# A change to a kernel

A Trainium2 kernel in Tile. Each change is traced through the code before it is run; then its result is given, and at the end why.

## The inputs

From the reference program:

~~~python
kernel_name = 'mk_macaron_d2_jaxref_r8_5292e3'
~~~

The reference program's inputs, by name, type and shape:

~~~text
L0_attn_x: float32 [2, 512, 512]
L0_attn_norm_w: float32 [512]
L0_attn_in_proj_w: float32 [18560, 512]
L0_attn_conv_w: float32 [10240, 4]
L0_attn_conv_b: float32 [10240]
L0_attn_dt_bias: float32 [128]
L0_attn_A_log: float32 [128]
L0_attn_Dp: float32 [128]
L0_attn_gnorm_w: float32 [8192]
L0_attn_out_proj_w: float32 [512, 8192]
L0_ffn_w1: int32 [5504, 64]
L0_ffn_s1: float32 [11008]
L0_ffn_w2: int32 [5504, 64]
L0_ffn_s2: float32 [11008]
L0_ffn_w3: int32 [5504, 64]
L0_ffn_s3: float32 [11008]
L1_attn_Wq: float32 [512, 512]
L1_attn_Wk: float32 [128, 512]
L1_attn_Wv: float32 [128, 512]
L1_attn_Wo: float32 [512, 512]
L1_ffn_Wq: float32 [64, 512]
L1_ffn_Wr: float32 [48, 64]
L1_ffn_aux_keys: float32 [128, 64]
L1_ffn_aux_values: float32 [128, 512]
L1_ffn_Wvd: float32 [32, 512]
L1_ffn_Wvu: float32 [512, 32]
L1_ffn_Wu1: float32 [128, 512]
L1_ffn_bu1: float32 [128]
L1_ffn_Wu2: float32 [1, 128]
L1_ffn_bu2: float32 [1]
L1_ffn_gate_w1: float32 []
L1_ffn_gate_bias: float32 []
L1_ffn_log_rel: float32 [128]
~~~

## The kernel

This version passes the check below. Parts that the changes do not touch are left out, as marked.

~~~python
from contextlib import ExitStack, contextmanager
import numpy as np
import concourse.bacc as bacc
import concourse.bass as bass
import concourse.tile as tile
from concourse import mybir
from concourse.bass_utils import run_bass_kernel_spmd as run_spmd
F32 = mybir.dt.float32
BF16 = mybir.dt.bfloat16
F32R = mybir.dt.float32r
I32 = mybir.dt.int32
AF = mybir.ActivationFunctionType
ALU = mybir.AluOpType
AX = mybir.AxisListType
P = 128
NB, S, D = 2, 512, 512
NT = NB * S // P
NC = S // P
# ... lines 19 to 24 left out
    tiles = [(k[4 * i : 4 * i + 4], [(n, 0, P)]) for n, k in enumerate(kinds) for i in range(2)]
# ... lines 26 to 49 left out
class Memory:
# ... lines 51 to 58 left out
        self.th, self.q, self.rq, self.at, self.wT = {}, {}, {}, {}, {}
# ... lines 60 to 84 left out
    def learn(self, b):
        nc, n, m = self.nc, self.n, self.m
        pz = self.k.ps("dd", [P, S], f"pmz{n}_{b}")
# ... lines 88 to 117 left out
    def query(self, b):
        nc, n, m = self.nc, self.n, self.m
        pq = self.k.ps("dd", [P, S], f"pmq{n}_{b}")
# ... lines 121 to 127 left out
    def route(self, b):
        nc, n, m, q = self.nc, self.n, self.m, self.q[b]
        pr = self.k.ps("dd", [P, S], f"pmr{n}_{b}")
# ... lines 131 to 137 left out
        ps = self.k.ps("y", [P, 2, NSLOT], f"psc{n}_{t}")
        nc.tensor.matmul(ps[:, 0, :], lhsT=self.rq[b][:, cs], rhs=m["rk"], start=True, stop=True)
        nc.tensor.matmul(ps[:, 1, :], lhsT=self.q[b][:, cs], rhs=m["m_keys"], start=True, stop=True)
        sc, at, rest = (
            self.pool.tile([P, NSLOT], F32, tag=x, name=f"{x}{n}_{t}", bufs=1 + (x == "at"))
            for x in ("sc", "at", "rest")
        )
        for i, (dst, size) in enumerate(((sc, RDIM), (at, BOT))):
            nc.vector.scalar_tensor_tensor(
                out=dst, in0=ps[:, i, :], scalar=1.0 / float(np.sqrt(size)), in1=m["rel"],
                op0=ALU.mult, op1=ALU.add,
            )
        top = self.pool.tile([P, 8], F32, tag="top", name=f"top{n}_{t}", bufs=2)
        nc.vector.max(out=top, in_=sc)
        nc.vector.match_replace(out=rest, in_to_replace=top, in_values=sc, imm_value=-3e38)
        nc.vector.tensor_tensor(out=rest, in0=rest, in1=sc, op=ALU.is_equal)
        nc.vector.scalar_tensor_tensor(
            out=at, in0=rest, scalar=-BIG, in1=at, op0=ALU.mult, op1=ALU.add
        )
        nc.vector.tensor_reduce(out=top[:, 0:1], in_=at, axis=AX.X, op=ALU.max, negate=True)
        nc.scalar.activation(
            at, at, AF.Exp, bias=top[:, 0:1], accum_out=self.sums[:, t : t + 1]
        )
        self.at[t] = at
    def weight(self, b, c):
        nc, n = self.nc, self.n
        if c == 0:
            self.wT[b] = self.work("wT", f"mw{n}_{b}")
        pw = self.k.ps("dd", [P, P], f"pmw{n}_{b}_{c}")
        nc.tensor.transpose(pw, self.at.pop(b * NC + c), self.k.ident)
        nc.scalar.copy(self.wT[b][:, c * P : (c + 1) * P], pw)
    def gate(self, b):
        nc, m = self.nc, self.m
        bs = slice(b * NC, (b + 1) * NC)
        g, sums = self.g[:, bs], self.sums[:, bs]
        nc.vector.tensor_scalar(
            out=g, in0=g, scalar1=1.0, scalar2=1.25, op0=ALU.add, op1=ALU.mult
        )
        nc.vector.tensor_tensor(out=g, in0=g, in1=self.u[:, bs], op=ALU.add)
        for one, two, op0, op1 in (
            (0.0, 5.0, ALU.max, ALU.min),
            (0.5, 1.0 / 1.5, ALU.subtract, ALU.mult),
            (0.0, 1.0, ALU.max, ALU.min),
        ):
            nc.vector.tensor_scalar(out=g, in0=g, scalar1=one, scalar2=two, op0=op0, op1=op1)
        nc.scalar.activation(g, g, AF.Tanh, bias=m["sc"][:, 2:3], scale=m["sc"][:, 1:2])
        nc.vector.reciprocal(sums, sums)
        nc.vector.tensor_scalar(
            out=g, in0=g, scalar1=1.0, scalar2=0.5, op0=ALU.add, op1=ALU.mult
        )
        nc.vector.scalar_tensor_tensor(
            out=g, in0=g, scalar=0.05, in1=g, op0=ALU.is_ge, op1=ALU.mult
        )
        nc.vector.scalar_tensor_tensor(
            out=g, in0=g, scalar=0.5, in1=sums, op0=ALU.mult, op1=ALU.mult
        )
    def add(self, t):
        nc = self.nc
        b, c = divmod(t, NC)
        po = self.k.ps("mm", [P, D], f"pmo{self.n}_{t}")
        nc.tensor.matmul(
            po, lhsT=self.wT[b][:, c * P : (c + 1) * P], rhs=self.m["slots"],
            start=True, stop=True,
        )
        x = self.k.x[t]
        nc.vector.scalar_tensor_tensor(
            out=x, in0=po, scalar=self.g[:, t : t + 1], in1=x, op0=ALU.mult, op1=ALU.add
        )
class Kernel:
    def __init__(self, tc, ctx, a, out):
        self.tc, self.nc, self.a, self.out = tc, tc.nc, a, out
        nc = self.nc
        self.const = ctx.enter_context(tc.tile_pool(name="const", bufs=1))
        self.xpool = ctx.enter_context(tc.tile_pool(name="xpool", bufs=1))
        self.dram = ctx.enter_context(
            tc.tile_pool(name="scratch", bufs=1, space=bass.MemoryType.DRAM)
        )
        masks = self.const.tile([P, 4, P], F32, name="masks")
        nc.sync.dma_start(out=masks, in_=a["masks"])
        self.ident = masks[:, 0, :]
        self.upper = masks[:, 1, :]
        self.below = masks[:, 2, :]
        self.ones = masks[:, 3, :]
        self.eps = self.const.tile([P, 2], F32, name="eps")
        nc.vector.memset(self.eps[:, 0:1], EPS)
        nc.vector.memset(self.eps[:, 1:2], 4.0 * EPS)
        self.npool = ctx.enter_context(tc.tile_pool(name="npool", bufs=1))
# ... lines 225 to 231 stand in the diff
            self.nc.sync.dma_start(out=self.x[t], in_=self.a["x"][t * P : (t + 1) * P, :])
    @contextmanager
    def ssm_const(self):
        with (
            self.tc.tile_pool(name="ssm_const", bufs=1) as pool,
            self.tc.tile_pool(name="early", bufs=1) as self.early,
        ):
            self.sc = pool
            self.small = pool.tile([P, 80 * 5 + 2 * NPT + KD], F32, name="small")
            self.later = pool.tile([P, S], F32, name="later")
            self.bias = pool.tile([P, 2, NH], F32, name="bias")
            yield
    @contextmanager
    def weights(self, name, w, w2):
        with (
            self.tc.tile_pool(name=f"w_{name}", bufs=w) as self.wpool,
            self.tc.tile_pool(name=f"w2_{name}", bufs=w2) as self.w2pool,
        ):
            yield
    @contextmanager
    def banks(self, name, **tags):
        with ExitStack() as ctx:
            self.psum = {
                tag: ctx.enter_context(
                    self.tc.tile_pool(name=f"{name}_{tag}", bufs=n, space=bass.MemoryType.PSUM)
                )
                for tag, n in tags.items()
            }
            yield
    def ps(self, tag, shape, name):
        if tag not in self.psum:
            tag = "s"
        return self.psum[tag].tile(shape, F32, tag=tag, name=name)
    def w(self, src, name):
        t = self.wpool.tile([P, KD, P], F32, tag="w", name=name)
        self.nc.sync.dma_start(out=t, in_=src)
        return t
    def w2(self, src, name):
        t = self.w2pool.tile([P, D], F32, tag="w2", name=name)
        self.nc.sync.dma_start(out=t, in_=src)
        return t
    def norm_parts(self, tag, each=None, gain=None, lazy=False):
        nc, pool = self.nc, self.npool
        mv = pool.tile([P, NT, 2], F32, tag="mv", name=f"mv_{tag}", bufs=2)
        rstd = pool.tile([P, NT], F32, tag="rstd", name=f"rstd_{tag}", bufs=2)
        new = lambda b: self.xpool.tile([P, KD, S], F32, tag=f"hT{b}", name=f"hT{b}_{tag}")
        hT = [None if lazy else new(b) for b in range(NB)]
        done = {}
        self.norm_values = mv, rstd
        def stats(t):
            st = pool.tile([P, 6], F32, tag="bnst", name=f"bnst_{tag}{t}", bufs=3)
            nc.vector.bn_stats(out=st, in_=self.x[t])
            nc.vector.bn_aggr(out=mv[:, t, :], in_=st)
        def root(t, to):
            nc.scalar.activation(
                rstd[:, t:to], mv[:, t:to, 1], AF.Sqrt, bias=self.eps[:, 0:1]
            )
        def centre(t):
            r = rstd[:, t : t + 1]
            h = pool.tile([P, D], F32, tag="h", name=f"h_{tag}{t}", bufs=3)
            nc.vector.tensor_scalar(
                out=h, in0=self.x[t], scalar1=mv[:, t, 0:1], scalar2=r,
                op0=ALU.subtract, op1=ALU.mult,
            )
            done[t] = h if each is None else each(t, h)
        def start(t):
            stats(t)
            root(t, t + 1)
            r = rstd[:, t : t + 1]
            nc.vector.reciprocal(r, r)
            centre(t)
        def over(t, to):
            nc.vector.reciprocal(rstd[:, t:to], rstd[:, t:to])
        self.norm_steps = stats, root, over, centre
        def turn(t, bank="tr"):
            h = done.pop(t)
            pt = self.ps(bank, [P, KD, P], f"hps_{tag}{t}")
            for k in range(KD):
                nc.tensor.transpose(pt[:, k, :], h[:, k * P : (k + 1) * P], self.ident)
            c = t % NC
# ... lines 312 to 316 left out
            else:
                nc.vector.tensor_tensor(
                    out=dst, in0=pt, in1=gain.unsqueeze(2).to_broadcast([P, KD, P]), op=ALU.mult
# ... lines 320 to 377 left out
        hT, _, turn = self.norm_parts(f"f{n}")
        return hT, self.norm_steps, turn
    def ffn(self, n, then=None, during=None):
# ... lines 381 to 441 left out
        def begin(ht):
            w1, w3, s, u = ws[ht]
            g = act[ht]
            x, r2, r7 = st[ht] = tuple(
                self.ps(tag, [P, S], f"f{tag}{n}_{ht}") for tag in ("mm", "dd", "y")
# ... lines 447 to 475 left out
        with tc.tile_pool(name=f"ffn{n}", bufs=2) as pool, self.in_order():
# ... lines 477 to 488 left out
            hT, steps, turn = self.normed or self.ffn_norm(n)
            stats, root, over, centre = steps
            self.normed = None
# ... lines 492 to 505 left out
            p0 = banks(0, "mm" if first else "y", "dd" if first else "y")
# ... lines 507 to 527 left out
            p1 = banks(1, "mm", "dd")
# ... lines 529 to 578 left out
    def ssm(self, hT, start, turn):
        tc, nc = self.tc, self.nc
        self.hT, self.start, self.turn = hT, start, turn
        with ExitStack() as ctx:
            self.sp = ctx.enter_context(tc.tile_pool(name="ssm", bufs=1))
            ctx.enter_context(self.banks("psum_s", tr=1, po=4, dd=1, mm=1, y=1))
# ... lines 585 to 613 left out
    def dt_z(self, b):
# ... lines 615 to 623 left out
        nc.vector.tensor_tensor(
            out=z[:, bs, :], in0=pz, in1=self.bias[:, 0:1, :].to_broadcast([P, NC, NH]), op=ALU.add
# ... lines 626 to 653 left out
    def a_dt(self, b):
# ... lines 655 to 661 left out
        nc.vector.scalar_tensor_tensor(
            out=e, in0=dt, scalar=-1.0, in1=self.bias[:, 1:2, :].to_broadcast([P, NC, NH]),
# ... lines 664 to 688 left out
    def ssm_setup(self, t, ht, hT):
        nc = self.nc
        if (t, ht) == (NC + 1, 1):
# ... lines 692 to 708 left out
            self.group_b(0, 0, late, "dd")
            self.group_c(0, 0, late, "dd")
# ... lines 711 to 721 left out
        elif (t, ht) == (NC + 3, 4):
            self.decay(0, "whole", "y")
            self.decay(0, "dt_end", "dd")
# ... lines 725 to 794 left out
    def group_cb(self, g, b, tag="tr"):
# ... lines 796 to 803 left out
        nc.vector.tensor_tensor(
            out=sh["CB"], in0=pc, in1=self.upper.unsqueeze(1).to_broadcast([P, NC, P]),
# ... lines 806 to 822 left out
    def times_c(self, cur):
# ... lines 824 to 828 left out
        self.nc.gpsimd.tensor_tensor(
            out=cur.Cs, in0=sh["CT"][:, P:].unsqueeze(1).to_broadcast([P, 2, S - P]),
# ... lines 831 to 840 left out
    def period(self, n):
        nc, sp, a = self.nc, self.sp, self.a
        at = lambda i: self.steps[i] if 0 <= i < len(self.steps) else None
        cur, p1, p2 = at(n), at(n - 1), at(n - 2)
        late = []
        if p1 is not None:
# ... lines 847 to 852 left out
            nc.vector.tensor_tensor(
                out=hc.rearrange(split, h=2), in0=p1.pt.rearrange(split, h=2),
                in1=dt.unsqueeze(3).to_broadcast([P, NC, 2, HP]), op=ALU.mult,
# ... lines 856 to 865 left out
        if cur is not None:
# ... lines 867 to 870 left out
            p = self.project(self.gw[OT_HID + cur.ct], b, f"cp_h{cur.n}", "dd")
# ... lines 872 to 892 left out
        if n == len(self.steps):
            self.gather(p2)
            hT, (stats, root, over, centre), turn = self.normed
# ... lines 896 to 1015 left out
        elif n == len(self.steps) + 1:
            self.normed[2](2, "dd")
            self.normed[2](3, "mm")
        elif n >= len(self.steps) - NC:
            if n == len(self.steps) - NC:
                self.normed = self.ffn_norm(1)
            self.normed[1][0](n - len(self.steps) + NC)
# ... lines 1023 to 1067 left out
        m["slots"] = pool.tile([P, D], F32, name="m_slots")
        nc.scalar.copy(m["slots"], p)
    def memory(self, n, then=None):
        nc, m = self.nc, self.m
        with self.tc.tile_pool(name=f"mem{n}", bufs=1) as pool:
# ... lines 1073 to 1099 left out
            for b in range(NB):
# ... lines 1101 to 1137 left out
                for c in range(NC):
                    t = b * NC + c
                    cs = slice(c * P, (c + 1) * P)
                    ps = self.ps("dd", [P, 2, NSLOT], f"psc{n}_{t}")
                    nc.tensor.matmul(ps[:, 0, :], lhsT=rq[:, cs], rhs=m["rk"], start=True, stop=True)
                    nc.tensor.matmul(
                        ps[:, 1, :], lhsT=q[:, cs], rhs=m["m_keys"], start=True, stop=True
                    )
                    sc, at = (
                        pool.tile([P, NSLOT], F32, tag=f"{x}", name=f"{x}{n}_{t}", bufs=2)
                        for x in ("sc", "at")
                    )
                    for i, (dst, size) in enumerate(((sc, RDIM), (at, BOT))):
                        nc.vector.scalar_tensor_tensor(
                            out=dst, in0=ps[:, i, :], scalar=1.0 / float(np.sqrt(size)),
                            in1=m["rel"], op0=ALU.mult, op1=ALU.add,
                        )
                    top = pool.tile([P, 8], F32, tag="top", name=f"top{n}_{t}", bufs=2)
                    rest = pool.tile([P, NSLOT], F32, tag="rest", name=f"rest{n}_{t}", bufs=2)
                    nc.vector.max(out=top, in_=sc)
                    nc.vector.match_replace(
                        out=rest, in_to_replace=top, in_values=sc, imm_value=-3e38
                    )
                    nc.vector.tensor_tensor(out=rest, in0=rest, in1=sc, op=ALU.is_equal)
                    nc.vector.scalar_tensor_tensor(
                        out=at, in0=rest, scalar=-BIG, in1=at, op0=ALU.mult, op1=ALU.add
                    )
                    nc.vector.tensor_reduce(
                        out=top[:, 0:1], in_=at, axis=AX.X, op=ALU.max, negate=True
                    )
                    nc.scalar.activation(
                        at, at, AF.Exp, bias=top[:, 0:1], accum_out=sums[:, t : t + 1]
                    )
                    nc.tensor.transpose(pw[:, c, :], at, self.ident)
                w = pool.tile([P, NC, P], F32, tag="wT", name=f"wT{n}_{b}", bufs=2)
                nc.scalar.copy(w, pw)
                wT.append(w)
            g = pool.tile([P, NT], F32, name=f"gate{n}")
            nc.scalar.activation(g, learned, AF.Tanh, bias=m["sc"][:, 0:1], scale=0.25)
            nc.vector.tensor_scalar(
                out=g, in0=g, scalar1=1.0, scalar2=1.25, op0=ALU.add, op1=ALU.mult
            )
            nc.vector.tensor_tensor(out=g, in0=g, in1=u, op=ALU.add)
            for one, two, op0, op1 in (
                (0.0, 5.0, ALU.max, ALU.min),
                (0.5, 1.0 / 1.5, ALU.subtract, ALU.mult),
                (0.0, 1.0, ALU.max, ALU.min),
            ):
                nc.vector.tensor_scalar(
                    out=g, in0=g, scalar1=one, scalar2=two, op0=op0, op1=op1
                )
            nc.scalar.activation(
                g, g, AF.Tanh, bias=m["sc"][:, 2:3], scale=m["sc"][:, 1:2]
            )
            nc.vector.tensor_scalar(
                out=g, in0=g, scalar1=1.0, scalar2=0.5, op0=ALU.add, op1=ALU.mult
            )
            nc.vector.scalar_tensor_tensor(
                out=g, in0=g, scalar=0.05, in1=g, op0=ALU.is_ge, op1=ALU.mult
            )
            nc.vector.reciprocal(sums, sums)
            nc.vector.scalar_tensor_tensor(
                out=g, in0=g, scalar=0.5, in1=sums, op0=ALU.mult, op1=ALU.mult
            )
            with self.in_order():
                if then is not None:
                    hT, _, turn = then()
                    stats, root, over, centre = self.norm_steps
                for t in range(NT):
                    b, c = divmod(t, NC)
                    po = self.ps("mm", [P, D], f"pmo{n}_{t}")
                    nc.tensor.matmul(
                        po, lhsT=wT[b][:, c, :], rhs=m["slots"], start=True, stop=True
                    )
                    nc.vector.scalar_tensor_tensor(
                        out=self.x[t], in0=po, scalar=g[:, t : t + 1], in1=self.x[t],
                        op0=ALU.mult, op1=ALU.add,
                    )
                    if then is None:
                        continue
                    stats(t)
                    if t % NC == NC - 1:
# ... lines 1220 to 1225 stand in the diff
                            centre(one)
                        for one in range(1, NC):
                            turn(one)
                if then is not None:
                    over(NC, NT)
                    for t in range(NC, NT - 1):
                        centre(t)
                    return hT, turn, centre
    def begin_last(self, pool):
        pairs = {}
        def work(tag, name):
            if tag == "wT":
                return pool.tile([P, S], F32, name=name)
            if self.tail is not None:
                return self.tail.tile([P, S], F32, name=name)
            if tag in ("acc", "q"):
                pair = self.ap.tile([P, 2, S], F32, tag="r2", name=name, bufs=2)
                pairs["th" if tag == "acc" else "rq"] = pair[:, 1, :]
                return pair[:, 0, :]
            return pairs.pop(tag)
        self.last, self.tail = Memory(self, 1, pool, work), None
    def end_last(self):
        m = self.last
        stats, root, over, centre = m.steps
        with self.in_order():
            for t in range(NC, NT):
                stats(t)
            root(NC, NT)
# ... lines 1254 to 1259 stand in the diff
        m.gelu(1)
        m.query(1)
        m.route(1)
        m.learned(1)
        m.gate(0)
        for c in range(NC):
            m.score(1, c)
            m.weight(1, c)
        for t in range(NC):
            m.add(t)
        m.gate(1)
        for t in range(NC, NT):
            m.add(t)
    def attention_setup(self, pool):
        nc, a = self.nc, self.a
        self.wv = self.w(a["a_wv"], "a_wv")
        self.ws = {t: self.w(a["a_wqk"][t], f"a_wqk{t}") for t in (4, 0, 1, 2, 3)}
        self.rope = pool.tile([P, 4, S], F32, name="rope")
        nc.sync.dma_start(out=self.rope, in_=a["rope"])
        self.future = pool.tile([P, S], F32, name="future")
        nc.sync.dma_start(out=self.future, in_=a["a_future"])
        self.spread = pool.tile([P, 7, P], F32R, name="spread")
        self.pick = pool.tile([P, 8, P], F32R, name="pick")
        nc.gpsimd.dma_start(out=self.spread, in_=a["a_spread"])
        nc.gpsimd.dma_start(out=self.pick, in_=a["a_pick"])
        self.awo = [self.w2(a["a_wo"][k], f"a_wo{k}") for k in range(KD)]
        self.mask = pool.tile([P, 2, P], BF16, name="mask")
        nc.gpsimd.tensor_copy(self.mask[:, 0, :], self.ident)
        nc.gpsimd.tensor_scalar(
            out=self.mask[:, 1, :], in0=self.below, scalar1=-BIG, scalar2=None, op0=ALU.mult
        )
        self.V = [pool.tile([P, NC, AKV, 32], F32, name=f"V{b}") for b in range(NB)]
        for v in self.V:
            nc.gpsimd.memset(v, 0.0)
            nc.gpsimd.memset(v[:, :, :, HD : HD + 1], 1.0)
        self.tops = [pool.tile([P, 4, 32], F32, name=f"top{i}") for i in range(NC)]
        for top in self.tops:
            nc.gpsimd.memset(top, 0.0)
    def attention(self, hT, *norm):
        self.hT = hT
        with self.tc.tile_pool(name="attn", bufs=1) as pool:
            self.ap = pool
            self.q2 = [pool.tile([P, NB, S], F32R, name=f"q2_{t}") for t in range(8)]
            self.k2 = [
                [pool.tile([P, NB, S], F32R, name=f"k2_{t}{i}") for i in range(2)]
                for t in range(2)
            ]
            self.mT, self.O = {}, {}
            with self.in_order():
                self.attend(*norm)
    def attend(self, turn, centre):
        units = [(0, 3), (2, 3), (0, 2), (0, 0, 1), (2, 2), (2, 0, 1)]
        self.st, self.wt, self.oT = {}, {}, {}
        first = [(0, u) for u in (4, 0, 1, 2, 3)]
        ahead = list(units)
# ... lines 1315 to 1320 stand in the diff
                self.rotated(*first[n - 2])
            p = self.ps("pq", [P, S], f"pqk_{n}") if n < len(first) else None
            rot = self.ps("pq", [P, S], f"prot_{n}") if 0 < n <= len(first) else None
            for half in range(2):
                if n < len(first):
                    self.qk(*first[n], half, p)
                if n > 3:
                    measure()
                if n < NC and half:
                    turn(NC + n, "mx")
            if n == 0:
                centre(NT - 1)
            if n == 1:
                self.project_values(0)
            if 0 < n <= len(first):
                self.rotate(*first[n - 1], rot)
            if n > 1:
                b, u = first[n - 2]
                tags = ("mx", "mx", "av", "s") if u == 4 else ("av", "s")
                for i, tag in enumerate(tags):
                    self.spread_out(b, u, i, tag)
        measure(len(ahead))
        self.turn_maxima(0, 0)
        jobs = {}
        def job(n, j, f, *args):
            jobs.setdefault((n, j), []).append((f, args))
        for t, u in ((0, 4), (2, 0), (4, 1), (6, 2), (8, 3)):
            job(t, 1, self.qk, 1, u, 0)
            job(t, 2, self.qk, 1, u, 1)
            job(t, 3, self.rotate, 1, u)
            job(t + 1, 0, self.rotated, 1, u)
            for i in range(4 if u == 4 else 2):
                n, j = divmod(4 * t + 5 + i, 4)
                job(n, j, self.spread_out, 1, u, i, "s")
        job(3, 3, self.project_values, 1)
        m = self.last
        stats, root, over, centre = m.steps
        def at(n, f, *args):
            job(*divmod(n, NC), f, *args)
        for c in range(NC):
            at(37 + 2 * c, self.out_turn, 0, c, 0, KD)
            at(38 + 2 * c, self.out_product, 0, c, 0, KD, "s")
            at(38 + 2 * c, stats, c)
            at(46 + c, centre, c)
            at(47 + c, m.turn, c)
            at(56 + 2 * c - (c == 3), m.score, 0, c)
            at(57 + 2 * c - (c == 3), m.weight, 0, c)
        at(45, root, 0, NC)
        jobs[divmod(46, NC)].insert(0, (over, (0, NC)))
        for n, f in ((51, m.learn), (52, m.query), (53, m.gelu), (54, m.route), (55, m.learned)):
            at(n, f, 0)
        for c in range(NC):
            for j, f, *tag in ((1, self.out_turn), (2, self.out_product, "mx")):
                n, j = divmod(4 * 14 + j + c, 4)
                job(n, j, f, 1, c, 0, KD - 1, *tag)
        tiles = [(b, t) for b in range(NB) for t in range(8)]
        steps = [(b, t, j) for b, t in tiles for j in range(NC)]
        order = {
            0: (units[0], "weigh", "weights", "normalise", units[1]),
            1: ("weights", units[2], "weigh", units[3]),
            2: ("weights", units[4], "weigh", units[5]),
            3: ("weights", "weigh"),
        }
        for n, (b, t, j) in enumerate(steps):
# ... lines 1385 to 1390 stand in the diff
                        self.weigh(*steps[n - 1])
                elif one == "normalise":
                    if n:
                        self.normalise(*tiles[n // NC - 1])
                elif to:
                    self.maxima(*to, *one)
            for f, args in jobs.get((n // NC, j), ()):
                f(*args)
            if j == NC - 1 and to:
                self.turn_maxima(*to)
        self.weigh(*steps[-1])
        self.normalise(*tiles[-1])
        k = KD - 1
        pt = self.ps("s", [P, NC, P], "pot_last")
        oT = self.ap.tile([P, NC, P], F32, tag="oT", name="oT_last", bufs=3)
        for c in range(NC):
            o = self.O[1][:, c].rearrange("p t d -> p (t d)")
            self.nc.tensor.transpose(pt[:, c, :], o[:, k * P :], self.ident)
# ... lines 1409 to 1414 stand in the diff
    def qk(self, b, u, half, p=None):
        nc, pool = self.nc, self.ap
        if half == 0:
            self.st[b, u] = {"p": self.ps("s", [P, S], f"pqk{u}_{b}") if p is None else p}
        st = self.st[b, u]
        ks = range(2 * half, 2 * half + 2)
        for k in ks:
            nc.tensor.matmul(
                st["p"], lhsT=self.ws[u][:, k, :], rhs=self.hT[b][:, k, :],
                start=k == 0, stop=k == KD - 1,
            )
        if half == 0:
            return
        hi, lo = (
            pool.tile([P, S], F32R, tag=x, name=f"{x}{u}_{b}", bufs=2) for x in ("hi", "lo")
        )
        self.parts(hi, lo, st["p"])
        f = 0 if u < 4 else 2
        r = pool.tile([P, 2, S], F32, tag="r2", name=f"r{u}_{b}", bufs=2)
        nc.vector.tensor_tensor(
            out=r[:, 0, :], in0=st["p"], in1=self.rope[:, f, :], op=ALU.mult
        )
        st["parts"], st["r"] = (hi, lo), r
    def rotate(self, b, u, p=None):
        nc = self.nc
        st = self.st[b, u]
        p = self.ps("s", [P, S], f"prot{u}_{b}") if p is None else p
        for i, x in enumerate(st["parts"]):
            nc.tensor.matmul(p, lhsT=self.spread[:, 0, :], rhs=x, start=i == 0, stop=i == 1)
        f = 0 if u < 4 else 2
        r = st["r"]
        nc.vector.tensor_tensor(out=r[:, 1, :], in0=p, in1=self.rope[:, f + 1, :], op=ALU.mult)
        nc.gpsimd.tensor_tensor(out=r[:, 0, :], in0=r[:, 0, :], in1=r[:, 1, :], op=ALU.add)
    def rotated(self, b, u):
        nc, pool = self.nc, self.ap
        st = self.st[b, u]
        r = st["r"]
        hi, lo = (
            pool.tile([P, S], F32R, tag="r" + x, name=f"r{x}{u}_{b}", bufs=2)
            for x in ("hi", "lo")
        )
        nc.scalar.copy(hi, r[:, 0, :])
        nc.gpsimd.tensor_tensor(out=lo, in0=r[:, 0, :], in1=hi, op=ALU.subtract)
        st["rparts"] = hi, lo
    def spread_out(self, b, u, n, tag):
        nc = self.nc
        parts = self.st[b, u]["rparts"]
        pd = self.ps(tag, [P, S], f"pd{u}_{b}_{n}")
        if u < 4:
            for i, x in enumerate(parts):
                nc.tensor.matmul(
                    pd, lhsT=self.spread[:, 1 + 2 * n + i, :], rhs=x, start=i == 0, stop=i == 1
                )
            nc.scalar.copy(self.q2[2 * u + n][:, b, :], pd)
            return
        half, i = divmod(n, 2)
        nc.tensor.matmul(pd, lhsT=self.spread[:, 5 + half, :], rhs=parts[i], start=True, stop=True)
        (nc.scalar.copy if i else nc.vector.tensor_copy)(self.k2[half][i][:, b, :], pd)
    def project_values(self, b):
        nc = self.nc
        pv = self.ps("s", [P, NC, AKV, HD], f"pv{b}")
        for c in range(NC):
            for k in range(KD):
                nc.tensor.matmul(
                    pv[:, c], lhsT=self.hT[b][:, k, c * P : (c + 1) * P], rhs=self.wv[:, k, :],
                    start=k == 0, stop=k == KD - 1,
                )
        nc.scalar.copy(self.V[b][:, :, :, :HD], pv)
    def maxima(self, b, t, first, *tiles):
        nc = self.nc
        ps = [self.ps("mx", [P, S], f"s{b}_{t}_{tiles[0]}_{first + y}") for y in range(2)]
        at, o = {}, 0
        for i in tiles:
            at[i] = slice(o, o + (i + 1) * P)
            o += (i + 1) * P
        for i in tiles:
            for y in range(2):
                rows = slice(32 * (first + y), 32 * (first + y) + 32)
                nc.tensor.matmul(
                    ps[y][:, at[i]], lhsT=self.q2[t][rows, b, i * P : (i + 1) * P],
# ... lines 1495 to 1516 left out
    def weights_of(self, b, t, j):
# ... lines 1518 to 1520 left out
        ps = [self.ps("pq", [P, 2, S], f"w{b}_{t}_{j}_{x}") for x in range(2)]
        for s in range(4):
            nc.tensor.matmul(
                ps[s // 2][:, s % 2, :P], lhsT=self.mask[:, 0, :], rhs=self.mask[:, 1, :],
# ... lines 1525 to 1557 left out
    def normalise(self, b, t):
# ... lines 1559 to 1569 left out
        nc.vector.tensor_tensor(
            out=self.O[b][:, :, t, :].rearrange("p c (s d) -> p c s d", d=HD),
            in0=pt[:, :, :, :HD],
            in1=r.unsqueeze(3).to_broadcast([P, NC, 4, HD]), op=ALU.mult,
# ... lines 1574 to 1595 left out
def body(tc, a, out):
    with ExitStack() as ctx:
        k = Kernel(tc, ctx, a, out)
        four = {"tr": 2, "mm": 2, "dd": 2, "y": 2}
# ... lines 1600 to 1605 left out
        with k.banks("psum_e", dd=2, y=2, tr=2, mm=2):
# ... lines 1607 to 1727 left out
~~~

## The check

Each version is built for the chip and then run in the instruction-level simulator with its race detector on. The run must end, and the outputs must be finite and agree with the reference within bounds. A version can fail by a data race, a semaphore race, a deadlock, NaN or inf, wrong values, a read of memory that it has not written, or a refusal by the build. The simulator fills memory that was never written with NaN and refuses most reads of bytes that still belong to an earlier tile. Tile gives a tile its slot at its first write; tiles of one tag take their slots in the order in which the code first writes them, while other ready work may be reordered; a deadlock over slots is found when the kernel is built.

## Change 1, to the kernel above

~~~diff
--- before.py
+++ after.py
@@ -225,7 +225,7 @@
         self.x = [
             self.xpool.tile([P, D], F32, name=f"x{t}", tag=f"x{t}") for t in range(NT)
         ]
-        self.normed = None
+        self.normed, self.ups = None, 0
         self.load(0)
     def load(self, b):
         for t in range(b * NC, (b + 1) * NC):
@@ -1220,6 +1220,7 @@
                         root(t + 1 - NC, t + 1)
                     if t == NC:
                         over(0, NC)
+                        self.keep_up(6, "dd")
                         for one in range(NC):
                             if one == NC - 1:
                                 turn(0)
@@ -1254,6 +1255,7 @@
             over(NC, NT)
             for t in range(NC, NT):
                 centre(t)
+                self.keep_up(2 if t > NC else 8, "y")
                 m.turn(t)
         m.spread()
         m.learn(1)
@@ -1315,6 +1317,7 @@
         def measure(n=1):
             for one in ahead[:n]:
                 self.maxima(0, 0, *one)
+                self.keep_up(2)
             del ahead[:n]
         for n in range(len(first) + 2):
             if n > 1:
@@ -1385,6 +1388,8 @@
             to = tiles[n // NC + 1] if n // NC + 1 < len(tiles) else None
             for one in order[j]:
                 if one == "weights":
+                    if j != 2:
+                        self.keep_up(1)
                     self.weights_of(b, t, j)
                 elif one == "weigh":
                     if n:
@@ -1409,6 +1414,14 @@
         self.nc.scalar.copy(oT, pt)
         for c in range(NC):
             self.out_product(1, c, k, KD, "mx", {k: oT[:, c, :]})
+    def keep_up(self, n, tag="s"):
+        p = self.ps(tag, [P, NC, P], f"up{self.ups}")
+        self.ups += 1
+        for _ in range(n):
+            self.nc.tensor.matmul(
+                p, lhsT=self.mask[:, 0, :],
+                rhs=self.mask[:, 1:2, :].to_broadcast([P, NC, P]), start=True, stop=True,
+            )
     def parts(self, hi, lo, x):
         self.nc.scalar.copy(hi, x)
         self.nc.vector.tensor_tensor(out=lo, in0=x, in1=hi, op=ALU.subtract)
~~~

### Trace

1. The hunks, in order.
 - Hunk 1: `self.normed, self.ups = None, 0` adds a Python counter and touches no memory.
 - Hunk 2: in `memory`, at `t == NC`, `self.keep_up(6, "dd")` adds one PSUM tile of tag "dd" and six matmuls.
 - Hunk 3: in `end_last`, for t = 4..7, `self.keep_up(2 if t > NC else 8, "y")` adds a tile of tag "y" and 8, 2, 2, 2 matmuls.
 - Hunk 4: in `measure`, `self.keep_up(2)` adds a tile of tag "s" after each `maxima`.
 - Hunk 5: in the main attention loop, `self.keep_up(1)` runs before `weights_of` unless j is 2, with tag "s".
 - Hunk 6: `keep_up` itself. Its tile is [P, 4, 128] F32; its operands are `self.mask[:, 0, :]` and a broadcast of `self.mask[:, 1:2, :]`.

2. Hunk 1. `self.ups` is set in `Kernel.__init__` before `self.load(0)`, and `keep_up` is a method of the same class. `name=f"up{self.ups}"` with `self.ups += 1` gives each tile its own name. Nothing else printed uses `ups`.

3. Are the operands of hunk 6 legal?
 - The stationary operand is [128, 128] BF16. The moving operand is [128, 4, 128] BF16 with a zero step in the middle dimension.
 - Partitions still come from dim 0, with one row per step, as the SBUF page of the Trainium skill demands. The repeated dimension is a later free dimension and is only read.
 - The moving size is 4 × 128 = 512, the stated maximum.
 - The output is 512 F32 = 2048 bytes per partition, exactly one bank.
 - Both inputs are BF16 and the output is fp32 in PSUM.
 - `to_broadcast` is applied to a slice `1:2` that kept its unit dimension, the same form as `self.bias[:, 0:1, :].to_broadcast([P, NC, NH])`.

4. Which values and bits result? `self.mask[:, 0, :]` is the identity and `self.mask[:, 1, :]` is `self.below` times `-BIG`, so the product is one finite term per element plus zeros.
 - Every matmul has `start=True`, so the second to eighth matmuls overwrite rather than add. No magnitude grows.
 - Nobody reads `p`, so no output depends on it.
 - Can the start clear another group's written-bits? The PSUM page of the Trainium skill says that a first matmul clears the bits of the whole bank over the quadrants written. The tile fills its whole bank and live tiles do not share a bank, so an open group in another tile keeps its bits.
 - The next tile in the slot starts after this tile is released. Its writes are ordered behind these by Tile, and PE matmuls complete in program order.

5. Who writes `self.mask` before hunk 2? Only `attention_setup` does:
 `nc.gpsimd.tensor_copy(self.mask[:, 0, :], self.ident)` and `nc.gpsimd.tensor_scalar(out=self.mask[:, 1, :], ...)`. Both halves are fully written.
 - Hunk 2 runs in `memory(n, then)`, whose return value `hT, turn, centre` matches the arguments of `attention(hT, *norm)`. So this memory precedes attention.
 - `attention_setup` is a separate method with its own `pool`, apart from the pool "attn" that `attention` opens. This permits a call before the memory. The call stands in left-out lines of `body`, so this point stays open.
 - If the setup comes first, Tile adds the GpSimd-to-PE wait for the read.

6. Hunk 2 slots. In `memory`, the earlier tiles of tag "dd" are `psc{n}_{t}`. Their readers are the two `scalar_tensor_tensor` calls in the same trip, long before the gate.
 - At t = 4 the tile takes a slot whose earlier users have all had their last access emitted.
 - The following `turn(0)` uses the default "tr", and `pmo` uses "mm". If "tr" falls back to "s", each tile there is filled and evacuated in one call.
 - The guard `if t == NC` makes it one call. The key "dd" resolves, since `psc` uses it in the same method. No cycle forms.

7. Hunk 3. Is the mask still allocated in `end_last`? `end_last` follows attention, and its work tiles may come from `self.tail`.
 - The mask belongs to the pool passed into `attention_setup`, not to "attn". That pool's end and the opening of `tail` are in left-out lines. The printed code shows no release before `end_last`; this also stays open.
 - Slots: "y" resolves, because `score` asks for "y" in the same phase (`psc{n}_{t}`), either as its own pool or as "s". The keep-up tile is closed after its 8 or 2 matmuls, and `m.turn(t)` then uses its own tile. The `score` tiles come later. No tile of the tag is printed as half written across the calls.

8. Hunk 4. Suspicion: does an "s" tile stay open across `measure`?
 - In the first phase `qk` receives `p` from "pq" (`pqk_{n}`), and `rotate` receives `prot_{n}` from "pq". Neither is "s".
 - The "s" users are `project_values(0)` at n = 1 and one `spread_out` tile per unit. Each is written and copied out within one call.
 - `measure` first acts at n = 4, at half 0 and half 1, while the two matmul halves accumulate in "pq". The keep-up tile is in another bank.
 - `for one in ahead[:n]` runs at most six times, because `ahead` has six units and each call deletes what it used. The last call, `measure(len(ahead))`, handles the remainder. The slot always has a finished predecessor.

9. Hunk 5 is the sharpest place. `qk(1, u, 0)` takes an "s" tile and half-fills it (`ks` = 0, 1). `qk(1, u, 1)` finishes it (`ks` = 2, 3). If "s" has a single slot, a keep-up tile between them would wait for a release that needs later matmuls on the same PE queue: a deadlock. The count by hand for t = 0, 2, 4, 6, 8:
 - At (t, 1), `order[1]` starts with "weights", so `keep_up(1)` runs first. The jobs of j = 1 come after the `for one in order[j]` loop, and `qk` half 0 opens the "s" tile there.
 - At (t, 2), "weights" comes with j = 2, and `if j != 2` skips the keep-up. The jobs then run `qk` half 1, which ends with `parts` and the rope multiply, the last readers.
 - At (t, 3), the keep-up takes "s" after those readers were emitted. `rotate` then takes the next tile, reads it and is done.
 
 So no keep-up lies inside the open interval.

10. Other "s" tiles in the loop:
 - `project_values` at (3, 3), and `spread_out` at (1, 1), (1, 2), (1, 3), (2, 0) for u = 4, are each complete in one call.
 - From trip 37, `m.score` and `m.weight` fill and read one tile per call.
 - `learn`, `query`, `route` and `out_turn` have left-out middles. Each takes its tile locally (`pz`, `pq`, `pr`), and the printed heads store no PSUM tile on the object.
 - The last trip, n = 63 with j = 3, issues a keep-up. After the loop `pot_last` takes "s" with no open predecessor.

11. Is the unread PSUM tile a race? Its writers are all TensorE, in program order, and no other engine touches it until the slot passes on by Tile's release. In space, no pool is added and one-bank tiles fit the existing tags, whose "s" tiles `[P, S]` F32 are the same 2 KiB.

12. Weighing. The riskiest slot access is the "s" tile between the two `qk` halves, closed by `if j != 2:`. The remaining risk is the lifetime of `self.mask`: its setup before the first memory, and its pool during `end_last`. Both lie in unprinted lines of `body`. Nothing printed shows a fault there, so the forecast is a pass.

Verdict before the run: it passes the check (chance of passing: 82 in 100).

### Result

The version passed the check. It also gave the right result on a Trainium2 chip.

## Why change 1 passed

A near version deadlocked:

~~~text
DeadlockException: Deadlock detected!
Tile up9_15257 (needed by I-15258, InstMatmult from kernel.py::1420) is waiting for a slot of tag 's' of pool 'psum_b_s' (bufs=1); all of that tag's slots are held by pqk4_1_15254.
If the tiles on a line above must be live at the same time, raise bufs= for their tag or give some of them another tag.
  line 1736, in kernel: with tile.TileContext(nc) as tc:
~~~

From that version to this one:

~~~diff
--- before.py
+++ after.py
@@ -1389,5 +1389,6 @@
             for one in order[j]:
                 if one == "weights":
-                    self.keep_up(1)
+                    if j != 2:
+                        self.keep_up(1)
                     self.weights_of(b, t, j)
                 elif one == "weigh":
~~~

The place most easily broken is the attention loop. `job(t, 1, self.qk, 1, u, 0)` opens an "s" tile with k = 0 and 1, and `job(t, 2, self.qk, 1, u, 1)` adds k = 2 and 3 and reads it. A job runs after its trip's `for one in order[j]` loop, and "weights" comes first at j = 2. An unguarded `self.keep_up(1)` there asks for the same tag while `pqk4_1` still needs its second half. `if j != 2:` keeps it out. At j = 1 the keep-up precedes the opening, and at j = 3 it follows the last readers.

The near version's message shows this: `up9` waits on tag 's' with bufs=1, held by `pqk4_1`. The count agrees: one tile in `memory` (up0), six from `measure` (up1 to up6), then j = 0, 1 and 2 of the first tile (up7, up8, up9).

The rule is the message's: with one slot, a new tile waits until the old one is released. The order comes from the code. The matmuls themselves are harmless: `start=True`, one 2 KiB bank, and a result nobody reads.

The trace in hindsight. The forecast was right, and step 9 decided it: its hand count of the `qk` halves against j finds the protecting line, and the near run confirms the "single slot" it only supposed.

Step 10 is false in "From trip 37, `m.score` and `m.weight`": trip 37 starts `self.out_turn`; `m.score` starts at 56 and `m.weight` at 57.

Steps 5 and 7 rested on left-out lines for the setup and life of `self.mask`; step 10 did so for the middles of `learn`, `query` and `route` and for all of `out_turn`. The pass settles the simulator side, and the separate right result on the chip shows no harm there. The name `up9` also fits step 5's order, `memory` before attention.

To carry over. When filler matmuls take a tile from a PSUM tag with one slot, list every tile of that tag filled in two separate calls and check that no filler is issued between the first call and the last reader.
